# A change to a kernel

A Trainium2 kernel in raw Bass. Each change is traced through the code before it is run; then its result is given, and at the end why.

## The inputs

From the reference program:

~~~python
kernel_name = 'mk_gnn_ffn_d1_gnn_r8_0d09bc'
_drawn_inputs = setup_inputs
def setup_inputs(seed: int=0):
    np.random.seed(seed)
    _w = jnp.asarray
    def _rec_inputs():
        import jax
        import jax.numpy as jnp
        _gk = jax.random.key(seed)
        x = -0.000125 + 0.9999 * jax.random.normal(jax.random.fold_in(_gk, 1), (8192, 512), jnp.float32)
        src = jax.random.randint(jax.random.fold_in(_gk, 2), (131072,), 0, 8192, jnp.int32)
        dst = jax.random.randint(jax.random.fold_in(_gk, 3), (131072,), 0, 8192, jnp.int32)
        _o = jnp.argsort(dst, stable=True)
        src = src[_o]
        dst = dst[_o]
        edge_weight = jax.random.uniform(jax.random.fold_in(_gk, 12), (131072,), jnp.float32, 0.0, 0.999998)
        return (x, src, dst, edge_weight)
    x, src, dst, edge_weight = _rec_inputs()
    def _L0_gnn_setup():
        import jax, jax.numpy as jnp
        import numpy as np
        N_NODES = 8192
        N_EDGES = 65536
        FEAT_DIM = 512
        EMBED_DIM = 512
        key = jax.random.key(seed)
        k1, k2, k3, k4, k5 = jax.random.split(key, 5)
        x = jax.random.normal(k1, (N_NODES, FEAT_DIM), dtype=jnp.float32)
        limit = float(np.sqrt(6.0 / (EMBED_DIM + FEAT_DIM)))
        weight = jax.random.uniform(k2, (EMBED_DIM, FEAT_DIM), dtype=jnp.float32, minval=-limit, maxval=limit)
        row = jax.random.randint(k3, (N_EDGES,), 0, N_NODES, dtype=jnp.int64)
        col = jax.random.randint(k4, (N_EDGES,), 0, N_NODES, dtype=jnp.int64)
        vals = jax.random.uniform(k5, (N_EDGES,), dtype=jnp.float32)
        return {'x': x, 'weight': weight, 'row': row, 'col': col, 'vals': vals}
    _L0_gnn_all = _L0_gnn_setup()
    _L0_gnn_in = {k: v for k, v in _L0_gnn_all.items() if k in ('weight',)}
    del _L0_gnn_all
    def _L0_ffn_setup():
        import jax, jax.numpy as jnp
        import numpy as np
        MARK_AX = 0
        OP_MUL = 1
        OPCODE_BASE = 2
        ALU_LO, ALU_HI = (64, 80)
        AX_CARRY_LO, AX_CARRY_HI = (96, 112)
        OUTPUT_LO, OUTPUT_HI = (128, 144)
        NIB_A, NIB_B, RESULT, OP_START = (0, 1, 2, 3)
        GE_DIM = 160
        N_POS = 8
        N_LAYERS = 7
        OPCODE = 27
        def _decode_nibble(x16):
            return jnp.argmax(x16 > 0.5, axis=-1).astype(x16.dtype)
        key = jax.random.key(seed)
        k1, k2, k3 = jax.random.split(key, 3)
        x_bd = jax.random.uniform(k1, (4, 1024, 512), dtype=jnp.float32)
        W = jax.random.normal(k2, (N_LAYERS, GE_DIM, GE_DIM), dtype=jnp.float32) * 0.05
        b = jax.random.normal(k3, (N_LAYERS, GE_DIM), dtype=jnp.float32) * 0.01
        return {'x_bd': x_bd, 'W': W, 'b': b}
    _L0_ffn_all = _L0_ffn_setup()
    _L0_ffn_in = {k: v for k, v in _L0_ffn_all.items() if k in ('W', 'b')}
    del _L0_ffn_all
    return {'x': x, 'src': src, 'dst': dst, 'edge_weight': edge_weight, 'L0_gnn_weight': _L0_gnn_in['weight'], 'L0_ffn_W': _L0_ffn_in['W'], 'L0_ffn_b': _L0_ffn_in['b']}
def setup_inputs(seed=0):
    import zlib
    import numpy as np
    out = dict(_drawn_inputs(seed))
    spreads = {}
    factors = {}
    for name, (base, spread) in spreads.items():
        noise = np.random.default_rng([zlib.crc32(name.encode()), seed]).standard_normal(out[name].shape)
        drawn = base * np.exp(spread * noise) if base else spread * noise
        out[name] = jnp.asarray(drawn.astype(out[name].dtype))
    for name, factor in factors.items():
        out[name] = (out[name] * factor).astype(out[name].dtype)
    return out
~~~

## The kernel

This version passes the check below. Parts that the changes do not touch are left out, as marked.

~~~python
from contextlib import ExitStack
from itertools import chain, islice
import concourse.bass as bass
from concourse import mybir
F32 = mybir.dt.float32
I32 = mybir.dt.int32
I16 = mybir.dt.int16
BF16 = mybir.dt.bfloat16
ALU = mybir.AluOpType
ACT = mybir.ActivationFunctionType
AX_X = mybir.AxisListType.X
def gnn_ffn(nc, x, src, dst, edge_weight, gnn_w, ffn_w, ffn_b, x_blocks, out):
    P = 128
    N, D = x.shape
    E = src.shape[0]
    T = N // P
    KD = D // P
    PARTS = 4
    NC = E // (P * PARTS)
    NS = NC + T - 1
    NSP = NC + T
    AHEAD = 8
    MORE = 2 * AHEAD
    CH = PARTS * NC
    KEY = 13
    QB = (NC * P).bit_length() - 1
    RING = 10
    KEPT = 32
    STAGED_PARTS = 2
    WIDE = T - KEPT + RING
    SEEDS, OUTS = 3, 3
    XS = 8
    FILLED = 44
    SR = 8
    AGG = 4
    TURN_SLOTS = 6
    FFN_AT = STAGED_PARTS * NC + 64
    LOADS = 16
    FIRST_LOADS = 4
    LT = T // LOADS
    LAST_STEPS = 40
    L, G = ffn_w.shape[0], ffn_w.shape[1]
    GH = G // 2
    GP = 96
    LH = L - 2
    QUARTERS = 4
    QT = T // QUARTERS
    GS = 216
    PASSES = -(-QT * P // GS)
    HOT_TILES = [(h * QT, QT) for h in range(QUARTERS - 1)] + [(T - QT, QT // 2), (T - QT // 2, QT // 2)]
    PIECES = 7
    RANK_BEHIND = (1, 1)
    FAR_BEHIND = 2
    SPREAD_BEHIND = 1
    PACK_BEHIND = 3
    MARK_AX, OP_MUL, OPVAL = 0, 1, 2 + 27
    IN_A, IN_B, IN_OP, RESULT = 0, 1, 3 + 27, 2
    NIB0, OUT0 = 64, 128
    EPS = 1e-5
    MAGIC = float(3 << 22)
    assert N == 1 << KEY and 1 << QB == NC * P and NC + T < D and T == 64 and 32 * PARTS <= P
    def sort_slots():
        yield "pack", 0, 0
        for k in range(1, QB + 1):
            if k > 7:
                yield "turn", k, 0
                for _ in range(TURN_SLOTS):
                    yield "rest", k, 0
                yield "turned", k, 0
            yield "flip", k, 0
            for j in reversed(range(min(k, 7) if k <= 7 else 7, k) if k > 7 else range(k)):
                yield "keys", k, j
                yield "weights", k, j
            if 7 < k < QB:
                yield "turn", k, 1
                for _ in range(TURN_SLOTS):
                    yield "rest", k, 1
                yield "turned", k, 1
                for j in reversed(range(7)):
                    yield "keys", k, j
                    yield "weights", k, j
        yield "index", 0, 0
        yield "source", 0, 0
        for what in ("maxima", "counts", "rows"):
            yield what + " summed", 0, 0
            for _ in range(TURN_SLOTS):
                yield "rest", 0, 0
            yield what, 0, 0
    TURNS = 2 * (QB - 7) - 1
    SORT_SLOTS = list(sort_slots())
    ON_TENSOR = ("turn", "maxima summed", "counts summed", "rows summed")
    assert sum(what == "turn" for what, _, _ in SORT_SLOTS) == TURNS
    assert sum(what == "weights" for what, _, _ in SORT_SLOTS) % 2 == 1
    def plan():
        vector_times = {"pack": 6.0, "flip": 0.3, "keys": 0.65, "weights": 0.65, "turned": 1.9, "maxima": 2.5,
                        "counts": 2.0, "rows": 2.0, "index": 0.4, "source": 0.8}
        turn, tile, start = 0.9, 3.43, 15.5
        vector, tensor, n, behind, inverts, b = 3.0, start, 0, [], [], 0
        end = start + T * tile + turn * (TURNS + 3)
        head, is_open = 0, False
        for g in range(2):
            for at, (what, _, _) in enumerate(SORT_SLOTS):
                if g and vector > end - 12.0 and not is_open:
                    head = at
                    break
                if what in ON_TENSOR:
                    while n < T - 1 and tensor + tile / 2 < vector:
                        tensor, n = tensor + tile, n + 1
                    behind.append((n, g, what))
                    vector = tensor = max(vector, tensor)
                    vector, tensor = vector + turn, tensor + turn
                    is_open = True
                elif what != "rest":
                    is_open = False
                vector += vector_times.get(what, 0.0)
                inverts.append(0)
                while b < LOADS and (vector > start + (b * LT + 1) * tile or what in ON_TENSOR and b <= n // LT):
                    inverts[-1], b = inverts[-1] + 1, b + 1
        inverts[-1] += LOADS - b
        return behind, inverts, head
    LAST = (PARTS - 1) * NS
    TURN_LAYER = [LAST + 20 + 20 * l for l in range(L - 2)]
    READ_LAYER = [at + 10 for at in TURN_LAYER]
    PREPARE = [LAST + NC + (h + 1) * QT for h in range(QUARTERS - 1)]
    RANK = [PREPARE[0] + 12, PREPARE[1] + 14]
    PLACE = [at + 14 for at in RANK]
    FIRST_HOTS = PLACE[0] + 1
    FIRST_PACK = PARTS * NS - 6
    assert READ_LAYER[-1] < PREPARE[0] and PLACE[0] < RANK[1] and PLACE[1] < PARTS * NS
    assert FIRST_HOTS + QT // 2 < FIRST_PACK
    BEHIND_TILE, INVERTS, HEAD = plan()
    HEAD_TURNS = sum(what == "turn" for what, _, _ in SORT_SLOTS[:HEAD])
    def slots_with_steps():
        left = [(g, slot) for g in range(1, PARTS) for slot in SORT_SLOTS[HEAD if g == 1 else 0:]]
        def share(what):
            return {"keys": 1.0, "weights": 0.9, "turned": 0.9, "flip": 0.4, "rest": 0.5}.get(what, 0.7)
        found = [0] * (PARTS * NS)
        for part in range(1, PARTS):
            shares = [share(what) for g, (what, _, _) in left if g == part]
            first, end = max(0, (part - 1) * NS - LAST_STEPS), part * NS - LAST_STEPS
            room, at = (end - first) / sum(shares), 0.0
            for of_one in shares:
                found[first + int(at * room)] += 1
                at += of_one
        return found
    ctx = ExitStack()
    with ctx:
        def sb(name, shape, dt=F32):
            return ctx.enter_context(nc.sbuf_tensor(name, shape, dt))
        def sem(name):
            return ctx.enter_context(nc.semaphore(name))
        h_dram = nc.dram_tensor("h_rows", [N, D], F32, kind="Internal").ap()
        EARLY = 2 * LH * 2 * GP + 4 * GP + 4 * 2 * GS
        AT_S = RING * D
        AT_EARLY = AT_S + SR * P
        AT_IOTA = AT_EARLY + EARLY
        AT_DATA = AT_IOTA + N // 2
        AT_SORT = AT_DATA + PARTS * 3 * NC
        AT_TAB = AT_SORT + 4 * NC
        REGION = AT_TAB + NSP + NC + T
        rows = sb("rows", [P, T * D + REGION])
        x1 = rows[:, 0:T * D].rearrange("p (t f) -> p t f", f=D)
        region = rows[:, T * D:T * D + REGION]
        summed_dram = nc.dram_tensor("summed_rows", [(T - KEPT) * P, D], F32, kind="Internal").ap()
        def carver(start, end):
            at = [start]
            def carve(n, dt=F32):
                at[0] += n
                assert at[0] <= end, (at[0], end)
                v = region[:, at[0] - n:at[0]]
                return v if dt == F32 else v.bitcast(dt)
            return carve
        carve = carver(0, AT_EARLY)
        wT = carve(KD * D).rearrange("p (k f) -> p k f", k=KD)
        all_xT = carve(XS * D)
        xT = all_xT.rearrange("p (s k n) -> p s k n", s=XS, k=KD)
        w_load = all_xT[:, (XS - KD) * D:XS * D].rearrange("p (k f) -> p k f", k=KD)
        carve = carver(AT_EARLY, AT_IOTA)
        h_out = carve(4 * D).rearrange("p (s f) -> p s f", s=4)
        junk = carve(D).bitcast(BF16).rearrange("p (s f) -> p s f", s=2)
        far_f = carve(NC)
        wide_ring = rows[:, KEPT * D:T * D + AT_S].rearrange("p (s f) -> p s f", s=WIDE)
        ring = region[:, 0:AT_S].rearrange("p (s f) -> p s f", s=RING)
        def ring_of(g):
            return (wide_ring, WIDE) if g < STAGED_PARTS else (ring, RING)
        spread = region[:, AT_S:AT_EARLY].rearrange("p (s n) -> p s n", s=SR)
        carve = carver(AT_EARLY, AT_IOTA)
        fwT_area = carve(2 * LH * 2 * GP)
        all_fwT = fwT_area[0:GP, :]
        seed_in = fwT_area[:, 0:SEEDS * D].rearrange("p (s f) -> p s f", s=SEEDS)
        fwT = all_fwT.rearrange("p (h l e) -> p h l e", h=2, l=LH)
        all_fw_in = carve(4 * GP)[0:GP, :]
        fw_in = all_fw_in.rearrange("p (s e) -> p s e", s=2)
        act_area = carve(4 * 2 * GS)
        summed_out = act_area[:, 0:OUTS * D].rearrange("p (s f) -> p s f", s=OUTS)
        act_f = act_area[0:GP, :].rearrange("p (b h n) -> p b h n", b=2, h=2)
        first_hot = act_area.bitcast(BF16).rearrange("p (t n) -> p t n", t=QT)
        fw_load = act_f.rearrange("p b h n -> p (b h n)")[0:GH, 0:2 * LH * G].rearrange("p (h l d) -> p h l d", h=2, l=LH)
        iota_n = region[:, AT_IOTA:AT_DATA].bitcast(I16)
        carve = carver(AT_DATA, AT_SORT)
        parts = [(carve(NC, I32), carve(NC), carve(NC)) for _ in range(PARTS)]
        dst_i, src_f, weight = ([part[i] for part in parts] for i in range(3))
        carve = carver(AT_SORT, AT_TAB)
        keys = [carve(NC), carve(NC)]
        rest = carve(2 * NC)
        swaps = [rest[:, i * NC // 2:(i + 1) * NC // 2].bitcast(I32) for i in range(2)]
        other_weights = rest[:, NC:2 * NC]
        below = other_weights[:, 0:NC // P * T]
        over = rest[0:T, 0:NSP]
        carve = carver(AT_TAB, REGION)
        tile_of = carve(NSP).bitcast(I32)
        chunk_end = carve(NC).bitcast(I32)
        tile_end = carve(T).bitcast(I32)
        carve = carver(0, AT_EARLY)
        two_hots = carve(QT * GS).bitcast(BF16).rearrange("p (s t n) -> p s t n", s=2, t=QT)
        hot = carve(QT * 2 * 16).rearrange("p (t s j) -> p t s j", t=QT, s=2)
        valid = carve(QT)
        f_both = carve(QT)
        f_both_i = carve(3 * QT, I32).rearrange("p (s t) -> p s t", s=3)
        f_pair = carve(2 * QT).rearrange("p (t s) -> p t s", t=QT)
        f_res = carve(4 * GS)[0:1, :].rearrange("p (s n) -> p s n", s=2)
        answer = carve(GS // 2)[0:1, :].bitcast(BF16)
        carve = carver(AT_SORT, AT_TAB)
        packed = carve(2 * GS)[0:PIECES, :].rearrange("p (s n) -> p s n", s=2)
        def slot_hot(h):
            return two_hots[:, h % 2] if h else first_hot
# ... lines 227 to 249 left out
        before = sb("before", [P, P])
# ... lines 251 to 275 left out
        psum = ctx.enter_context(nc.psum_tensor("psum", [P, 8 * D], F32))
        banks = psum[:, 0:AGG * D].rearrange("p (t f) -> p t f", t=AGG)
        def bank(i, n=1):
            return psum[:, i * D:(i + n) * D]
        FAR_BANK, LOW_BANK, KEY_BANK, WEIGHT_BANK = 4, 4, 6, 7
        def ranks(h):
            return bank((7, 7, 6, 4)[h])[:, 0:QT + 1]
        def pack_bank(h):
            return bank(5 + 2 * (h % 2))[0:PIECES, 0:GS]
        spread_bank, out_bank = bank(6)[:, 0:GS], bank(4)[0:1, 0:2 * GS]
        def turned_layer(l):
            return bank(5 + l % 2)[0:GH, 0:2 * G]
# ... lines 288 to 305 left out
        s_wtr, s_wev = sem("w_transposed"), sem("w_evacuated")
        s_mean = sem("x_means_known")
        s_sd, s_rstd = sem("x_deviations"), sem("x_deviations_inverted")
        s_xt = [sem(f"xT_loaded{j}") for j in range(XS // 2)]
        s_mm, s_hev = sem("multiplied"), sem("h_evacuated")
        s_far, s_far_turned, s_far_known = sem("far_column"), sem("far_turned"), sem("far_known")
        s_hst = [sem(f"h_stored{u}") for u in range(4)]
        s_gat = [sem(f"rows_gathered{k}") for k in range(RING)]
        s_landed = sem("chunks_landed")
        s_free = sem("slots_free")
        s_fill = sem("late_rows_filled")
        s_near = sem("needed_rows_stored")
        s_seed_in = [sem(f"seed_rows_loaded{k}") for k in range(SEEDS)]
        s_summed = [sem(f"summed_rows_stored{k}") for k in range(OUTS)]
        s_op = sem("spreads_ready")
        s_done = sem("steps_summed")
        s_seed = sem("banks_seeded")
        s_agg = sem("tiles_added")
        s_fw, s_win, s_fb = sem("ffn_w_loaded"), sem("ffn_in_loaded"), sem("ffn_b_loaded")
        s_fz = sem("ffn_in_cleared")
        s_fwt, s_fwe = sem("ffn_w_transposed"), sem("ffn_w_evacuated")
        s_ev = sem("tile_steps")
        s_norm = sem("normalise_steps")
        s_gain = sem("gain_and_shift_ready")
        s_alldev = sem("all_deviations")
        s_seq = sem("place_steps")
        s_y = sem("outputs_but_one_hots")
        s_ln = sem("answer_steps")
        s_mark = sem("marks_ready")
        s_rank2 = sem("quarter_ranked")
        s_place = sem("quarter_placed")
        s_hotf = sem("slot_hots_ready")
        s_pk = sem("features_packed_psum")
        s_pke = sem("features_packed")
        s_fs = [sem(f"layer_half{h}_summed") for h in range(2)]
        s_fa = [sem(f"layer_half{h}_ready") for h in range(2)]
        s_res = sem("results_summed")
        s_sp = sem("answers_spread")
        s_spe = sem("answers_picked")
        s_more = sem("further_passes_known")
        s_hot = sem("one_hots_added")
        s_out = sem("stored")
        r_hotf, r_pk, r_pke = sem("further_hots_ready"), sem("further_packed_psum"), sem("further_packed")
        r_fs = [sem(f"further_half{h}_summed") for h in range(2)]
        r_fa = [sem(f"further_half{h}_ready") for h in range(2)]
        r_res, r_ln, r_answer = sem("further_summed"), sem("further_steps"), sem("further_answers")
        r_sp, r_added, r_out = sem("further_spread"), sem("further_added"), sem("further_stored")
        block = ctx.enter_context(nc.Block())
        def counters(eng, *names):
            found = [ctx.enter_context(eng.register(name)) for name in names]
            for register in found:
                eng.reg_mov(register, 0)
            return found
        def ranges(g, i):
            first, last = max(0, i - NC + 1), min(T - 1, i)
            return ({"min_val": g * T + 1 + first, "max_val": g * T + 1 + last},
                    {"min_val": g * NC + 1 + i - last, "max_val": g * NC + 1 + i - first})
        def not_below_zero(eng, loaded, wanted):
            for of, to in zip(loaded, wanted):
                eng.reg_alu(to, of, 0, ALU.max)
        def row_of(g):
            return slice(32 * g, 32 * g + 1)
        SORT_STEPS = {"pack": 3, "flip": 1, "keys": 3, "weights": 2}
        BY_SCALAR = (TURNS, HEAD_TURNS) + (0,) * (PARTS - 2)
        def weights_of(g):
            return other_weights, weight[g]
        def progress(turn):
            steps = turns = buffer = 0
            for what, _, _ in SORT_SLOTS:
                if what == "turn":
                    if turns == turn:
                        break
                    turns += 1
                steps += SORT_STEPS.get(what, 0)
                buffer ^= what == "weights"
            return steps, buffer
        @block.sync
        def _(sp):
            def load_edges(g):
                for to, given, done_by in zip((src_f[g].bitcast(I32), dst_i[g], weight[g]), (src, dst, edge_weight), s_edge[g]):
                    sp.dma_start(to, given.rearrange("(g p t) -> g p t", g=PARTS, p=P)[g]).then_inc(done_by, 16)
            def load_x(i):
                n = T // LOADS
                sp.dma_start(x1[:, i * n:(i + 1) * n, :],
                             x[i * n * P:(i + 1) * n * P, :].rearrange("(t p) f -> p t f", p=P)).then_inc(s_x[i], 16)
            def load_pair(b):
                if b >= XS // 2:
                    sp.wait_ge(s_mm, 2 * b - XS + 2)
                elif 2 * b >= XS - KD:
                    sp.wait_ge(s_wtr, KD)
                j = b % (XS // 2)
                sp.dma_start(xT[:, 2 * j:2 * j + 2, :, :].rearrange("p s k n -> p s (k n)"),
                             x_blocks[2 * b:2 * b + 2, :, :].rearrange("t p f -> p t f")).then_inc(s_xt[j], 16)
            sp.dma_start(w_load, gnn_w.rearrange("(k p) f -> p k f", p=P)).then_inc(s_w, 16)
            load_edges(0)
            for i in range(FIRST_LOADS):
                if i < 2:
                    load_pair(i)
                load_x(i)
            for b in range(2, XS // 2):
                load_pair(b)
            to_fill = iter(range(FILLED, T, 2))
            more_x, more_edges = iter(range(FIRST_LOADS, LOADS)), iter(range(1, PARTS))
            for n in range(T):
                if n >= FILLED:
                    sp.wait_ge(s_fill, 16 * ((n - FILLED) // 2 + 1))
                sp.wait_ge(s_hev, n + 1)
                sp.dma_start(h_dram[n * P:(n + 1) * P, :], h_out[:, n % 4, :]).then_inc(s_hst[n % 4], 16)
                if n % 2:
                    if n // 2 + XS // 2 < T // 2:
                        load_pair(n // 2 + XS // 2)
                    late = next(to_fill, None) if n >= 2 * (LOADS - FIRST_LOADS) else None
                    if late is not None:
                        sp.dma_start(h_dram[late * P:(late + 2) * P, :], x[late * P:(late + 2) * P, :]).then_inc(s_fill, 16)
                    continue
                i = next(more_x, None)
                if i is not None:
                    load_x(i)
                    continue
                g = next(more_edges, None)
                if g is not None:
                    load_edges(g)
            def load_ffn():
                sp.wait_ge(s_fz, 3)
                for k in range(OUTS):
                    sp.wait_ge(s_summed[k], 16 * len(range(k, STAGED_PARTS * (T - KEPT), OUTS)))
                for h in range(2):
                    sp.dma_start(fw_load[:, h, :, :], ffn_w[1:L - 1, h * GH:(h + 1) * GH, :].rearrange("l e d -> e l d")
                                 ).then_inc(s_fw, 16)
                    yield
                with nc.allow_non_contiguous_dma(reason="columns of the first layer, and the biases: a few hundred words"):
                    for r, s, c in ((0, 0, IN_A), (2, 0, IN_B), (1, 1, IN_A), (3, 1, IN_B),
                                    *((r, s, IN_OP) for r in range(4, PIECES) for s in range(2))):
                        for h in range(2):
                            sp.dma_start(fw_in[r:r + 1, s, h * GP:h * GP + GH], ffn_w[0:1, h * GH:(h + 1) * GH, c]
                                         ).then_inc(s_win, 16)
                            yield
                    for h in range(2):
                        e = slice(h * GH, (h + 1) * GH)
                        sp.dma_start(bias[0:GH, h, :], ffn_b[0:L - 1, e].rearrange("l e -> e l")).then_inc(s_fb, 16)
                        yield
                        sp.dma_start(fw_out[0:GH, h:h + 1], ffn_w[L - 1, RESULT:RESULT + 1, e].rearrange("a e -> e a")
                                     ).then_inc(s_fb, 16)
                        yield
                    sp.dma_start(b_out[:, :], ffn_b[L - 1:L, RESULT:RESULT + 1]).then_inc(s_fb, 16)
            def landed(c):
                sp.wait_ge(s_gat[c % RING], 16 * (c // RING + 1))
                sp.sem_inc(s_landed, 1)
            ffn = load_ffn()
            for c in range(CH):
                landed(c)
                if c >= FFN_AT and c % 2 == 0:
                    next(ffn, None)
            out_v = out.rearrange("(t p) f -> p t f", p=P)
            late = OUT0 + 32
            def store_hots(h):
                for k, (first, n) in enumerate(HOT_TILES):
                    if first // QT == h:
                        sp.wait_ge(s_hot, k + 1)
                        sp.dma_start(out_v[:, first:first + n, OUT0:late], x1[:, first:first + n, OUT0:late]).then_inc(s_out, 16)
            for h in range(QUARTERS):
                t = slice(h * QT, (h + 1) * QT)
                sp.wait_ge(s_y, (h + 1) * QT)
                sp.dma_start(out_v[:, t, late:D], x1[:, t, late:D]).then_inc(s_out, 16)
                sp.dma_start(out_v[:, t, 0:OUT0], x1[:, t, 0:OUT0]).then_inc(s_out, 16)
                if h:
                    store_hots(h - 1)
            go, = counters(sp, "sp_more")
            sp.wait_ge(s_more, 1)
            sp.reg_load(go, more)
            store_hots(QUARTERS - 1)
            with sp.If_ne(go, 0):
                sp.wait_ge(r_added, 1)
                for h in range(QUARTERS):
                    t = slice(h * QT, (h + 1) * QT)
                    sp.dma_start(out_v[:, t, OUT0:late], x1[:, t, OUT0:late]).then_inc(r_out, 16)
                sp.wait_ge(r_out, 16 * QUARTERS)
            sp.wait_ge(s_out, 16 * (2 * QUARTERS + len(HOT_TILES)))
        @block.gpsimd
        def _(pool):
            pool.iota(iota_p[:, :], [[1, P]], base=0, channel_multiplier=0,
                      allow_small_or_imprecise_dtypes=True).then_inc(s_const, 1)
            pool.iota(part_i[:, :], [[0, 1]], base=0, channel_multiplier=1).then_inc(s_const, 1)
            pool.iota(iota_n, [[1, N]], base=0, channel_multiplier=0,
                      allow_small_or_imprecise_dtypes=True).then_inc(s_const, 1)
            pool.memset(ones[:, :], 1.0).then_inc(s_const, 1)
            pool.wait_ge(s_const, 4)
            pool.affine_select(out=ident[:, :], in_=ones[:, :], compare_op=ALU.is_equal, fill=0.0, base=0,
                               pattern=[[1, P]], channel_multiplier=-1).then_inc(s_const, 1)
            pool.affine_select(out=before[:, :], in_=ones[:, :], compare_op=ALU.is_gt, fill=0.0, base=0,
                               pattern=[[1, P]], channel_multiplier=-1).then_inc(s_const, 1)
            pool.iota(rev[:, :], [[0, 4], [-1, 16]], base=16, channel_multiplier=0,
                      allow_small_or_imprecise_dtypes=True).then_inc(s_const, 1)
            ends = counters(pool, *[f"chunk_end{k}" for k in range(MORE)])
            ended, far_read, far = counters(pool, "chunk_ended", "rows_read", "rows_wanted")
            held = [None]
            def slot_free(c):
                g, i = divmod(c, NC)
                if held[0] != c // MORE:
                    pool.wait_ge(s_tab, g + 1)
                    pool.reg_load(ends, chunk_end[row_of(g), i // MORE * MORE:(i // MORE + 1) * MORE])
                    held[0] = c // MORE
                not_below_zero(pool, ends[i % MORE:i % MORE + 1], [ended])
                pool.wait_ge(s_done, ended)
                pool.sem_inc(s_free, 1)
            def near_rows_stored():
                pool.wait_ge(s_far_known, 1)
                pool.reg_load(far_read, far_i[0:1, 1:2])
                pool.reg_alu(far, far_read, 0, ALU.max)
                for u in range(4):
                    pool.wait_ge(s_hst[u], far)
                    pool.sem_inc(s_near, 1)
            for c in range(CH):
                g, i = divmod(c, NC)
                into, n_slots = ring_of(g)
                if c >= n_slots:
                    slot_free(c - n_slots)
                if c >= RING:
                    pool.wait_ge(s_gat[c % RING], 16 * (c // RING))
                if i == 0:
                    pool.wait_ge(s_index, g + 1)
                if c == 0:
                    pool.wait_ge(s_sd, LOADS)
                    near_rows_stored()
                if c + 1 == T - KEPT:
                    pool.wait_ge(s_mm, T)
                if c == NC:
                    for u in range(4):
                        pool.wait_ge(s_hst[u], 16 * (T // 4))
                pool.indirect_dma_start(
                    into[:, (c + 1) % n_slots, :], None, h_dram,
                    bass.IndirectOffsetOnAxis(ap=dst_i[g][:, i:i + 1], axis=0),
                ).then_inc(s_gat[c % RING], 16)
            for h in range(QUARTERS):
                pool.wait_ge(s_mark, h + 1)
                for n in range(h * QT, (h + 1) * QT):
                    pool.tensor_scalar(x1[:, n, :], x1[:, n, :], gain[:, n:n + 1], shift[:, n:n + 1],
                                       ALU.mult, ALU.add).then_inc(s_y, 1)
        @block.scalar
        def _(act):
            act.preload_act_table(ACT.Sqrt)
            act.wait_ge(s_w, 16)
            sums = [0]
            def row_sum(a, func, bias, into):
                if sums[0] > 1:
                    act.wait_ge(s_sum, sums[0] - 1)
                act.activation(junk[:, sums[0] % 2, :], a, func, bias=bias, accum_out=into).then_inc(s_sum, 1)
                sums[0] += 1
            for k in range(KD):
                row_sum(w_load[:, k, :], ACT.Copy, 0.0, w_sum[:, k:k + 1])
            act.wait_ge(s_sum, sums[0])
            act.activation(w_sum[:, KD:2 * KD], w_sum[:, 0:KD], ACT.Copy, scale=-1.0 / D).then_inc(s_wmean, 1)
            act.wait_ge(s_wmean, 1)
            for k in range(KD // 2):
                act.activation(w_load[:, k, :], w_load[:, k, :], ACT.Identity, bias=w_sum[:, KD + k:KD + k + 1]
                               ).then_inc(s_wc, 1)
            def x_sums(n):
                act.wait_ge(s_x[n // LT], 16)
                row_sum(x1[:, n, :], ACT.Copy, 0.0, x_sum[:, n:n + 1])
            def x_means(b):
                act.wait_ge(s_sum, sums[0])
                act.activation(x_neg[:, b * LT:(b + 1) * LT], x_sum[:, b * LT:(b + 1) * LT], ACT.Copy, scale=-1.0 / D
                               ).then_inc(s_mean, 1)
                act.wait_ge(s_mean, b + 1)
            def x_squares(n):
                row_sum(x1[:, n, :], ACT.Square, x_neg[:, n:n + 1], x_sq[:, n:n + 1])
            def x_deviations(b):
                act.wait_ge(s_sum, sums[0])
                act.activation(x_sd[:, b * LT:(b + 1) * LT], x_sq[:, b * LT:(b + 1) * LT], ACT.Sqrt, bias=eps[:, 0:1],
                               scale=1.0 / D).then_inc(s_sd, 1)
            def w_out(k):
                act.wait_ge(s_wtr, k + 1)
                act.activation(wT[:, k, :], bank(k), ACT.Copy).then_inc(s_wev, 1)
            def h_rows_out(n):
                act.wait_ge(s_mm, n + 1)
                if n % LT == 0:
                    act.wait_ge(s_rstd, n // LT + 1)
                if n >= 4:
                    act.wait_ge(s_hst[n % 4], 16 * (n // 4))
                act.activation(h_out[:, n % 4, :], bank(n % 4), ACT.Copy, scale=x_rstd[:, n:n + 1]).then_inc(s_hev, 1)
            turned_out = [0, 0]
            def turn_out(g):
                turn = turned_out[g]
                turned_out[g] += 1
                buffer = progress(turn)[1]
                act.wait_ge(s_turn_k[g], turn + 1)
                act.activation(keys[buffer], turned_keys, ACT.Copy).then_inc(s_key_in[g], 1)
                act.wait_ge(s_turn_w[g], turn + 1)
                act.activation(weights_of(g)[buffer], turned_weights, ACT.Copy).then_inc(s_wgt_in[g], 1)
            def turns_out(n):
                for tile, g, what in BEHIND_TILE:
                    if tile == n and what == "turn":
                        turn_out(g)
            def statistics():
                for b in range(LOADS):
                    for n in range(b * LT, (b + 1) * LT):
                        x_sums(n)
                        yield
                    x_means(b)
                    yield
                    for n in range(b * LT, (b + 1) * LT):
                        x_squares(n)
                        yield
                    x_deviations(b)
                    yield
            known = statistics()
            def some_statistics(units):
                for _ in range(units):
                    next(known, None)
            act.wait_ge(s_v, 1)
            for k in range(KD):
                w_out(k)
            some_statistics(2 * LT + 2)
            for n in range(T):
                h_rows_out(n)
                turns_out(n)
                some_statistics(4)
            OUTSIDE = T - KEPT
            def outside(u):
                g, n = divmod(u, T)
                return g * OUTSIDE + n - KEPT if n >= KEPT else None
            def load_seed(k):
                g, n = divmod(k, OUTSIDE)
                if g > STAGED_PARTS:
                    return
                mine = slice(n * P, (n + 1) * P)
                if g:
                    stored = k - OUTSIDE
                    act.wait_ge(s_summed[stored % OUTS], 16 * (stored // OUTS + 1))
                act.dma_start(seed_in[:, k % SEEDS, :], summed_dram[mine, :] if g else x[KEPT * P:, :][mine, :]
                              ).then_inc(s_seed_in[k % SEEDS], 16)
            def seed(u):
                if u >= AGG:
                    act.wait_ge(s_agg, u - AGG + 1)
                k = outside(u)
                given = x1[:, u % T, :]
                if k is not None and u // T <= STAGED_PARTS:
                    act.wait_ge(s_seed_in[k % SEEDS], 16 * (k // SEEDS + 1))
                    given = seed_in[:, k % SEEDS, :]
                act.activation(bank((u + 1) % AGG), given, ACT.Copy).then_inc(s_seed, 1)
            def seed_read(u):
                k = outside(u)
                if k is not None and u // T <= STAGED_PARTS:
                    act.wait_ge(s_seed, u + 1)
                    load_seed(k + SEEDS)
            def add_up(u, n):
                act.wait_ge(s_done, ended[0])
                k = outside(u)
                if k is not None and u // T < STAGED_PARTS:
                    if k >= OUTS:
                        act.wait_ge(s_summed[k % OUTS], 16 * (k // OUTS))
                    act.activation(summed_out[:, k % OUTS, :], bank((u + 1) % AGG), ACT.Copy).then_inc(s_agg, 1)
                else:
                    act.activation(x1[:, n, :], bank((u + 1) % AGG), ACT.Copy).then_inc(s_agg, 1)
            def put_by(u):
                k = outside(u)
                if k is not None and u // T < STAGED_PARTS:
                    n = k % OUTSIDE
                    act.wait_ge(s_agg, u + 1)
                    act.dma_start(summed_dram[n * P:(n + 1) * P, :], summed_out[:, k % OUTS, :]
                                  ).then_inc(s_summed[k % OUTS], 16)
            def read_pack(h):
                act.wait_ge(s_pk, h + 1)
                act.activation(packed[:, h % 2, :], pack_bank(h), ACT.Copy).then_inc(s_pke, 1)
            ends = counters(act, *[f"tile_end{k}" for k in range(AHEAD)])
            ended = counters(act, "tile_ended")
            act.wait_ge(s_hev, T)
            for u in range(AGG):
                seed(u)
            for u in range(4):
                act.wait_ge(s_hst[u], 16 * (T // 4))
            for k in range(SEEDS):
                load_seed(k)
            for u in range(PARTS * T):
                g, n = divmod(u, T)
                if n == 0:
                    act.wait_ge(s_tab, g + 1)
                if n % AHEAD == 0:
                    act.reg_load(ends, tile_end[row_of(g), n:n + AHEAD])
                not_below_zero(act, ends[n % AHEAD:n % AHEAD + 1], ended)
                act.wait_ge(s_const, 7)
                if g < PARTS - 1:
                    add_up(u, n)
                else:
                    act.wait_ge(s_done, ended[0])
                    act.activation(x1[:, n, :], bank((u + 1) % AGG), ACT.Copy, accum_out=all_sum[:, n:n + 1]).then_inc(s_agg, 1)
                if u + AGG < PARTS * T:
                    seed(u + AGG)
                    seed_read(u + AGG - 1)
                    put_by(u)
                if g == PARTS - 1:
                    act.wait_ge(s_agg, u + 1)
                    if n:
                        act.wait_ge(s_ev, 2 * n)
                    act.activation(neg_mean[:, :], all_sum[:, n:n + 1], ACT.Copy, scale=-1.0 / D).then_inc(s_ev, 1)
                    act.wait_ge(s_ev, 2 * n + 1)
                    act.activation(bank(LOW_BANK), x1[:, n, :], ACT.Square, bias=neg_mean[:, 0:1],
                                   accum_out=all_sq[:, n:n + 1]).then_inc(s_ev, 1)
                    if n == T - 2:
                        read_pack(0)
                    if n % QT == QT - 1:
                        quarter = slice(n + 1 - QT, n + 1)
                        act.wait_ge(s_ev, 2 * n + 2)
                        act.activation(all_sd[:, quarter], all_sq[:, quarter], ACT.Sqrt, bias=eps[:, 0:1], scale=1.0 / D
                                       ).then_inc(s_alldev, 1)
            act.wait_ge(s_fb, 16 * 5)
            for h in range(QUARTERS):
                for l in range(L - 1):
                    for e in range(2):
                        act.wait_ge(s_fs[e], h * (L - 1) + l + 1)
                        act.activation(act_f[:, l % 2, e, :], bank(2 * (l % 2) + e)[0:GP, 0:2 * GS], ACT.Relu,
                                       bias=bias[:, e, l:l + 1]).then_inc(s_fa[e], 1)
# ... lines 718 to 737 left out
        def _(dve):
            steps = [0]
            def step(ins):
                steps[0] += 1
                ins.then_inc(s_v, 1)
                dve.wait_ge(s_v, steps[0])
# ... lines 744 to 753 left out
                def both(a, j):
                    return a.rearrange("p (b s d) -> p b s d", s=2, d=1 << (j if j < 7 else j - 7))
                def pairs(a, j):
                    return both(a, j)[:, :, 0, :], both(a, j)[:, :, 1, :]
                def single(a, j):
                    return a.rearrange("p (b d) -> p b d", d=1 << (j if j < 7 else j - 7))
# ... lines 760 to 880 left out
            def invert(b):
                dve.wait_ge(s_sd, b + 1)
                dve.reciprocal(x_rstd[:, b * LT:(b + 1) * LT], x_sd[:, b * LT:(b + 1) * LT]).then_inc(s_rstd, 1)
                inverted[0] += 1
# ... lines 885 to 911 left out
            def read_layer(l):
                dve.wait_ge(s_fz, 4)
                dve.wait_ge(s_fwt, l + 1)
                dve.tensor_copy(fwT[0:GH, :, l, :].rearrange("p h (s e) -> p h s e", s=2)[:, :, :, 0:GH],
                                turned_layer(l).rearrange("p (h s e) -> p h s e", h=2, s=2)).then_inc(s_fwe, 1)
            seq = [0]
            def done(ins):
                seq[0] += 1
                ins.then_inc(s_seq, 1)
                dve.wait_ge(s_seq, seq[0])
            def prepare(h):
                t = slice(h * QT, (h + 1) * QT)
                def wide(a, n):
                    return a[:, t].unsqueeze(2).to_broadcast([P, QT, n])
# ... lines 926 to 964 left out
            def place_quarter(h):
                t = slice(h * QT, (h + 1) * QT)
                dve.wait_ge(s_rank2, h + 1)
                dve.scalar_tensor_tensor(slot_of[:, t], ranks(h)[:, 0:QT], 1.0, marked[:, t], ALU.add, ALU.mult)
                done(dve.tensor_scalar(filled[:, h:h + 1], ranks(h)[0:1, QT:QT + 1], 1.0 / GS, None, ALU.mult))
                dve.tensor_scalar(active[:, h, :], iota_p[0:1, 0:PASSES], filled[:, h:h + 1], None, ALU.is_lt
                                  ).then_inc(s_place, 1)
                dve.wait_ge(s_place, h + 1)
            def hot_of_tile(h, i, hots):
                n = h * QT + i
                return dve.tensor_scalar(hots[:, i, :], iota_n[:, 1:GS + 1], slot_of[:, n:n + 1], None, ALU.is_equal)
            def slot_hots(h):
                for i in range(QT):
                    last = hot_of_tile(h, i, slot_hot(h))
                    if i == QT - 1:
                        last.then_inc(s_hotf, 1)
                    if i % 2:
                        yield
            prepared = [prepare(h) for h in range(QUARTERS)]
            first_hots = slot_hots(0)
            def beside_last_walk(at):
                for l in range(LH):
                    if at == READ_LAYER[l]:
                        read_layer(l)
                if at == PREPARE[0]:
                    dve.memset(zeros[:, :], 0.0)
                    dve.memset(ones_b[:, :], 1.0)
                    done(dve.memset(upto[:, :, :], 0.0))
                for h in range(len(PREPARE)):
                    if at >= PREPARE[h]:
                        next(prepared[h], None)
                for h in range(len(PLACE)):
                    if at == PLACE[h]:
                        place_quarter(h)
                if at >= FIRST_HOTS:
                    next(first_hots, None)
            dve.wait_ge(s_mm, T)
            following = chain(second, *[sort_edges(g) for g in range(2, PARTS)])
            for at, slots in enumerate(slots_with_steps()):
                build(*divmod(at, NS))
                for _ in range(slots):
                    next(following)
                if at >= LAST:
                    beside_last_walk(at)
                if at == SR:
                    dve.wait_ge(s_sd, LOADS)
                    for u in range(4):
                        dve.wait_ge(s_hst[u], 16 * (T // 4))
                    for cleared in (all_fw_in, bias.rearrange("p h l -> p (h l)"), fw_out[:, :]):
                        dve.memset(cleared, 0.0).then_inc(s_fz, 1)
                if at == LAST + SR + 1:
                    dve.wait_ge(s_seed, (STAGED_PARTS + 1) * T)
                    dve.memset(all_fwT, 0.0).then_inc(s_fz, 1)
            def answers(settle, wanted):
                settle(dve.tensor_scalar(f_res[:, 0, :], out_bank, b_out[:, 0:1], MAGIC, ALU.add, ALU.add))
                settle(dve.tensor_scalar(f_res[:, 1, :], f_res[:, 0, :], MAGIC, 0.0, ALU.subtract, ALU.max))
                settle(dve.tensor_scalar(f_res[:, 0, :], f_res[:, 1, :], 15.0, None, ALU.min))
                dve.scalar_tensor_tensor(answer, f_res[:, 0, GS:2 * GS], 16.0, f_res[:, 0, 0:GS], ALU.mult, ALU.add
                                         ).then_inc(wanted, 1)
            def known_slots(first, n):
                t = slice(first, first + n)
                dve.tensor_scalar(valid[:, 0:n], slot_of[:, t], GS + 0.5, None, ALU.is_lt)
            def pick(first, n, unread):
                for i in range(n):
                    last = dve.scalar_tensor_tensor(unread[:, i, :], iota_n[:, 1:GS + 1], slot_of[:, first + i:first + i + 1],
                                                    spread_bank, ALU.is_equal, ALU.mult, accum_out=f_both[:, i:i + 1])
                return last
            def nibble_hots(first, n, settle):
                t = slice(first, first + n)
                dve.scalar_tensor_tensor(valid[:, 0:n], slot_of[:, t], 0.5, valid[:, 0:n], ALU.is_gt, ALU.mult)
                settle(dve.tensor_copy(f_both_i[:, 0, 0:n], f_both[:, 0:n]))
                dve.tensor_scalar(f_both_i[:, 1, 0:n], f_both_i[:, 0, 0:n], 15, None, ALU.bitwise_and)
                settle(dve.tensor_scalar(f_both_i[:, 2, 0:n], f_both_i[:, 0, 0:n], 4, None, ALU.arith_shift_right))
                settle(dve.scalar_tensor_tensor(f_pair[:, 0:n, :].rearrange("p t s -> p s t"), f_both_i[:, 1:3, 0:n], 1.0,
                                                valid[:, 0:n].unsqueeze(1).to_broadcast([P, 2, n]), ALU.add, ALU.mult))
                settle(dve.tensor_tensor(hot[:, 0:n].rearrange("p t s j -> p (t s) j"),
                                         iota_p[:, 1:17].unsqueeze(1).to_broadcast([P, 2 * n, 16]),
                                         f_pair[:, 0:n, :].rearrange("p t s -> p (t s)").unsqueeze(2).to_broadcast([P, 2 * n, 16]),
                                         ALU.is_equal))
            def add_pairs(first, n):
                t = slice(first, first + n)
                return dve.scalar_tensor_tensor(x1[:, t, OUT0:OUT0 + 32], hot[:, 0:n].rearrange("p t s j -> p t (s j)"), 2.0,
                                                x1[:, t, OUT0:OUT0 + 32], ALU.mult, ALU.add)
# ... lines 1048 to 1079 left out
            def again(ins):
                ins.then_inc(r_ln, 1)
                dve.reg_add(settled, settled, 1)
                dve.wait_ge(r_ln, settled)
# ... lines 1084 to 1106 left out
        def _(pe):
            pe.wait_ge(s_const, 5)
            def turn_w():
                pe.wait_ge(s_wc, KD)
                for k in range(KD):
                    for j in range(KD):
                        last = pe.transpose(bank(k)[:, j * P:(j + 1) * P], w_load[:, j, k * P:(k + 1) * P], ident[:, :])
                    last.then_inc(s_wtr, 1)
            def multiply(n):
                pe.wait_ge(s_xt[n // 2 % (XS // 2)], 16 * (n // XS + 1))
                if n < 4:
                    pe.wait_ge(s_wev, KD)
                else:
                    pe.wait_ge(s_hev, n - 3)
                for k in range(KD):
                    last = pe.matmul(bank(n % 4), xT[:, n % XS, k, :], wT[:, k, :], start=(k == 0), stop=(k == KD - 1))
                last.then_inc(s_mm, 1)
# ... lines 1124 to 1138 left out
            def turn_maxima(g):
                steps, buffer = progress(TURNS)
                pe.wait_ge(s_sort[g], steps)
                for b in range(NC // P):
                    last = pe.transpose(bank(KEY_BANK)[:, b * P:(b + 1) * P], keys[buffer][:, b * P:(b + 1) * P], ident[:, :])
                last.then_inc(s_stair[g], 1)
            def sum_counts(g):
                pe.wait_ge(s_fin[g], 2)
                blocks = NC // P
                for b in range(blocks):
                    pe.matmul(counted[:, 0:T], ones[:, :], below[:, b * T:(b + 1) * T],
                              start=(b == 0), stop=(b == blocks - 1))
                for b in range(blocks):
                    last = pe.matmul(counted[0:T, T:T + 1], below[:, b * T:(b + 1) * T], ones[:, 0:1],
                                     start=(b == 0), stop=(b == blocks - 1))
                last.then_inc(s_stair[g], 1)
            def sum_rows(g):
                buffer = progress(TURNS)[1]
                pe.wait_ge(s_fin[g], 3)
                pe.matmul(turned_keys, ones[0:T, :], over[:, 0:NC], start=True, stop=True)
                pe.matmul(counted[:, 0:T], ones[0:T, :], over[:, NC:NSP], start=True, stop=True)
                pe.matmul(turned_weights, ones[0:T - 1, :], keys[1 - buffer][0:T - 1, :],
                          start=True, stop=True).then_inc(s_stair[g], 1)
# ... lines 1162 to 1181 left out
            def turn_layer(l):
                pe.wait_ge(s_fw, 32)
                if l >= 2:
                    pe.wait_ge(s_fwe, l - 1)
                for d in range(2):
                    for e in range(2):
                        o = d * G + e * GH
                        last = pe.transpose(turned_layer(l)[:, o:o + GH], fw_load[:, e, l, d * GH:(d + 1) * GH],
                                            ident[0:GH, 0:GH])
                last.then_inc(s_fwt, 1)
            def rank_quarter(h):
                t = slice(h * QT, (h + 1) * QT)
                pe.wait_ge(s_mark, h + 1)
                if h:
                    pe.wait_ge(s_place, h)
                if h == 3:
                    pe.wait_ge(s_ln, 1)
                pe.matmul(ranks(h), ones[:, :], upto[:, h, :], start=True, stop=False)
                pe.matmul(ranks(h)[:, 0:QT], before[:, :], marked[:, t], start=False, stop=True).then_inc(s_rank2, 1)
            def sum_pack(h, hots, into):
                for i in range(QT):
                    last = pe.matmul(into, f_in[:, h * QT + i, 0:PIECES], hots[:, i, :], start=(i == 0), stop=(i == QT - 1))
                return last
            def pack_quarter(h):
                pe.wait_ge(s_hotf, h + 1)
                if h == 0:
                    pe.wait_ge(s_fwe, LH)
                elif h == 1:
                    pe.wait_ge(s_place, 2)
                else:
                    pe.wait_ge(s_pke, h - 1)
                sum_pack(h, slot_hot(h), pack_bank(h)).then_inc(s_pk, 1)
# ... lines 1214 to 1216 left out
            def add_step(g, i):
# ... lines 1218 to 1229 left out
                pe.wait_ge(s_seed, tile_wanted)
                landed_in, n_slots = ring_of(g)
                pe.matmul(banks[:, bass.ds(pe.snap(tile_wanted) % AGG, 1), :].rearrange("p t f -> p (t f)"),
                          spread[:, slot % SR, :],
                          landed_in[:, bass.ds(pe.snap(chunk_wanted) % n_slots, 1), :].rearrange("p s f -> p (s f)"),
                          start=False, stop=True, skip_group_check=True).then_inc(s_done, 1)
            following = chain.from_iterable(((g, what) for what, _, _ in SORT_SLOTS[HEAD if g == 1 else 0:])
                                            for g in range(1, PARTS))
            for at, slots in enumerate(slots_with_steps()):
                add_step(*divmod(at, NS))
                for of_part, what in islice(following, slots):
                    of_sort(of_part, what)
                for l in range(LH):
                    if at == TURN_LAYER[l]:
                        turn_layer(l)
                for h in range(len(RANK)):
                    if at == RANK[h]:
                        rank_quarter(h)
                if at == FIRST_PACK:
                    pack_quarter(0)
            assert turned == [TURNS] * PARTS
            half_rows = [slice(e * GP, (e + 1) * GP) for e in range(2)]
            def halves(l):
                return [bank(2 * (l % 2) + e)[0:GP, 0:2 * GS] for e in range(2)]
            def first_layer(e, of_pass):
                for s in range(2):
                    last = pe.matmul(halves(0)[e][:, s * GS:(s + 1) * GS], fw_in[0:PIECES, s, half_rows[e]], packed[:, of_pass, :],
                                     start=True, stop=True)
                return last
            def layer(l, d, e):
                return pe.matmul(halves(l)[e], fwT[:, d, l - 1, half_rows[e]], act_f[:, (l - 1) % 2, d, :],
                                 start=(d == 0), stop=(d == 1))
            def last_layer():
                for d in range(2):
                    last = pe.matmul(out_bank, fw_out[:, d:d + 1], act_f[:, (L - 2) % 2, d, :],
                                     start=(d == 0), stop=(d == 1))
                return last
            def spread_answers():
                return pe.matmul(spread_bank, ones_b[:, :], answer, start=True, stop=True)
            def begin_pass(h):
                pe.wait_ge(s_pke, h + 1)
                for e in range(2):
                    first_layer(e, h % 2).then_inc(s_fs[e], 1)
            def spread_quarter(h):
                pe.wait_ge(s_ln, h + 1)
                if h:
                    pe.wait_ge(s_spe, h)
                else:
                    pe.wait_ge(s_place, 3)
                spread_answers().then_inc(s_sp, 1)
# ... lines 1280 to 1339 left out
_INS = ["x", "src", "dst", "edge_weight", "L0_gnn_weight", "L0_ffn_W", "L0_ffn_b"]
def kernel(**inputs):
# ... lines 1342 to 1347 left out
    for name in _INS:
        a = _np.ascontiguousarray(inputs[name])
        arrays[f"in_{name}"] = a
        args.append(nc.dram_tensor(f"in_{name}", a.shape, _mybir.dt.from_np(a.dtype), kind="ExternalInput").ap())
# ... lines 1352 to 1355 left out
    args.append(nc.dram_tensor("in_x_blocks", blocks.shape, _mybir.dt.from_np(blocks.dtype), kind="ExternalInput").ap())
    args.append(nc.dram_tensor("out_0", inputs["x"].shape, _mybir.dt.float32, kind="ExternalOutput").ap())
# ... lines 1358 to 1361 left out
~~~

## The check

Each version is built for the chip and then run in the instruction-level simulator with its race detector on. The run must end, and the outputs must be finite and agree with the reference within bounds. A version can fail by a data race, a semaphore race, a deadlock, NaN or inf, wrong values, a read of memory that it has not written, or a refusal by the build. The simulator fills memory that was never written with NaN and refuses most reads of bytes that still belong to an earlier tile. The race detector takes semaphore waits and drains, with what follows from them, as order. Queue order serves between TensorE's matmuls and transposes, except in the row-tile case below; on another engine it does not order a compute instruction's write after an earlier compute instruction's read, whatever the distance. It also counts as data races, when nothing orders them, two engines on one PSUM bank and 32-partition quadrant, reads included; two matmuls from different row tiles of one tiling mode into one bank and quadrant; and two Pool instructions in which different Q7 cores both read or both write the same 16 partitions, the cores being counted from each operand's start partition. A wait on an engine's compute instruction covers its earlier compute instructions. Most reads of SBUF or PSUM bytes last written under another tensor's name are refused, padding included.

## Change 1, to the kernel above

~~~diff
--- before.py
+++ after.py
@@ -26,7 +26,7 @@
     QB = (NC * P).bit_length() - 1
     RING = 10
     KEPT = 32
-    STAGED_PARTS = 2
+    STAGED_PARTS = 1
     WIDE = T - KEPT + RING
     SEEDS, OUTS = 3, 3
     XS = 8
~~~

### Trace

1. One hunk: `STAGED_PARTS` goes from 2 to 1. It reaches `ring_of` (which of `wide_ring` and `ring` a part gathers into), `FFN_AT`, `outside`/`load_seed`/`seed`/`add_up`/`put_by` (`summed_dram`, `seed_in`, `summed_out`, `s_summed`), `load_ffn`'s waits, and the `s_seed` wait before `dve.memset(all_fwT, 0.0)`.

2. Numbers: E = 131072, so NC = 131072/(128·4) = 256, T = 64, NS = 319, CH = 1024, RING = 10, WIDE = 64−32+10 = 42. `FFN_AT` falls from 576 to 320. No tensor size depends on the constant, so no space sum changes.

3. Staging counts. Is `s_summed` still met? Part 0 stores 32 outside tiles, k = 0..31. `load_seed` for g = 1 waits `16 * (stored // OUTS + 1)` with stored 0..31. The last waits are 16·11 for k = 0 and 1 and 16·10 for k = 2, and `len(range(k, 32, 3))` gives 11, 11, 10. The producer and both consumers agree.

4. Seeds in parts 1 and 2. For u = 96 (part 1, tile 32), `seed` takes `seed_in` because u // T = 1 <= 1, and `add_up` writes `x1[:, 32, :]` because 1 < 1 is false. For u = 160, `x1` is seeded, behind `act.wait_ge(s_agg, u - AGG + 1)`, which covers the write at u = 96. That closes.

5. Does `add_up` at u = 96 overwrite wide slot 0, which held part 0 rows? `act.wait_ge(s_done, ended[0])` there needs part 1 steps, which come after all 319 steps of part 0 on TensorE, and those are its readers. Closed.

6. `load_ffn` starts at c = 320 and waits for all of `s_summed`. Could SyncE stall the steps by this? Gather 320 itself waits for chunk 310's end, so part 0 is summed by then; the stores need no later chunk. `fw_load` in `act_area` is written after those stores. `all_fwT` is cleared after `s_seed` reaches 128, by when the `seed_in` readers are done. These close.

7. Change of rings on the Pool queue. `ring` is the last ten slots of `wide_ring`: `wide_ring` starts at KEPT·D and holds 32 tiles of `x1` first, so ring slot r is wide slot 32+r. A chunk c lands in slot (c+1) % n_slots. Question: does `slot_free(c - n_slots)` still cover the previous holder where the ring narrows?

8. Before the change the switch was at c = 512. Ring slot 513 % 10 = 3 is wide 35, last held by c+1 = 497, c = 496; the wait is on chunk 502, which covers it. Wide 32..41 last held chunks 493..502, all at or below 502, so every trip was closed.

9. After the change the switch is at c = 256. 256 % 42 = 4, so wide slots 32..41 last held c+1 = 242..251, chunks 241..250. Trips:
   - c = 256: ring slot 257 % 10 = 7, wide 39, last holder c+1 = 249, chunk 248. The wait is `slot_free(246)`.
   - c = 257: wide 40, holder chunk 249, wait on 247.
   - c = 258: wide 41, holder chunk 250, wait on 248.
   - c = 259: ring slot 0, wide 32, holder chunk 241, wait on 249; covered.
   Three gathers therefore write slots two chunks before their readers are waited for.

10. Does another wait close it? For c = 256 the code also has `pool.wait_ge(s_gat[c % RING], 16 * (c // RING))`, which shows that gather 246 landed. `s_index` at 2 comes from part 1's sort, whose slots `slots_with_steps` places before step 319−40 = 279, while chunk 248 is read near step 248+61. The `s_hst` waits concern stores of h. `s_tab` at 1 is old. None covers the matmul on chunk 248, whose read is `landed_in[:, bass.ds(pe.snap(chunk_wanted) % n_slots, 1), :]`. Its `s_done` increment comes after that of chunk 246.

11. `build` and the start of `add_step` are partly left out, but a wait on TensorE or VectorE cannot hold back the Pool gather. The exact filling of `chunk_end` is unseen; its use is the end of the named chunk. The Trainium skill's DMA page has the issuing sequencer wait on a semaphore before dispatch, with the engines themselves waiting on none, so nothing later holds this write.

12. Forecast: the gather of chunk 256 writes the bytes of chunk 248 with no order against TensorE's read of them, on every schedule. Wrong sums could follow if the write lands early, but the race detector meets the unordered pair first. The staging counts and `load_ffn` hold.

Verdict before the run: it fails with a data race (chance of passing: 4 in 100).

### Result

The version failed with a data race.

~~~text
RaceCondition: Single-core race (core 0)
WRITE(rows) without proper synchronization with prior op WRITE(rows) that updates rows_gathered8 to 400, but this WRITE only waited on rows_gathered8 >= 384. Both are SDMA packets (numbered per (queue, engine) ring, over the whole run, in the order their producers registered them): prior is packets on SWDGE queue 0 (qPoolDynamic) engines 0,1,2,3,4,5,6,7,8,9,10,11,12,13,14,15 (#248 on engine 0); current is packets on SWDGE queue 0 (qPoolDynamic) engines 0,1,2,3,4,5,6,7,8,9,10,11,12,13,14,15 (#256 on engine 0): same ring (engine 0), but no packet from #248 up to (not including) #256 carries DMB  [cut]
Prior Instruction I-4091 :  PL DMACopy out=[dt.float32@rows_set+36352:[[51776, 128], [1, 512]]] in=[dt.float32@h_rows_set:[[512, 8192], [1, 512]], dt.int32@rows_set+47288:[[51776, 128], [1, 1]], R[Pool_last_index_4089]] queue=qPoolDynamic mode=Copy oob_is_err=True cce_op=AluOpType.bypass single_packet=False ant_dge_precooked=False  update:S[rows_gathered8]+=16
Current Instruction I-4156 :  PL DMACopy out=[dt.float32@rows_set+36352:[[51776, 128], [1, 512]]] in=[dt.float32@h_rows_set:[[512, 8192], [1, 512]], dt.int32@rows_set+47808:[[51776, 128], [1, 1]], R[Pool_last_index_4154]] queue=qPoolDynamic mode=Copy oob_is_err=True cce_op=AluOpType.bypass single_packet=False ant_dge_precooked=False  update:S[rows_gathered6]+=16
~~~

## Trying a fix

Step 9 found it: the write at 36352 = 64·512 + 7·512 is ring slot 7, wide slot 39, and `rows_gathered8` at 400 = 16·25 is chunk 248. Gather 256, though, waits for chunk 246. Gathers 256 to 258 must wait for their slots' true last holders.

~~~diff
--- before.py
+++ after.py
@@ -509,4 +509,7 @@
                 pool.wait_ge(s_done, ended)
                 pool.sem_inc(s_free, 1)
+            def place(c):
+                n_slots = ring_of(c // NC)[1]
+                return (c + 1) % n_slots + (T - KEPT if n_slots == RING else 0)
             def near_rows_stored():
                 pool.wait_ge(s_far_known, 1)
@@ -520,5 +523,5 @@
                 into, n_slots = ring_of(g)
                 if c >= n_slots:
-                    slot_free(c - n_slots)
+                    slot_free(max([c - n_slots] + [b for b in range(c) if place(b) == place(c)]))
                 if c >= RING:
                     pool.wait_ge(s_gat[c % RING], 16 * (c // RING))
~~~

Gathers 256, 257 and 258 now wait for chunks 248, 249 and 250; every other wait stays as it was, and `s_free` still rises once per call. Those chunks belong to part 0, so none needs gather 256, and no deadlock follows. All three ends lie in the register block 240 to 255. The end of a chunk orders both its landing and its TensorE read. The left-out start of `add_step` and a fault hidden behind the first remain risks. Chance of passing: 86 in 100.

The patched version passed the check.

The run confirms that waiting for chunks 248 to 250 before gathers 256 to 258 ends the reported race, in the simulator only; the patched version was not run on a chip. The patch cures the fault and keeps one staged part. Only the waits of those three gathers differ; gather 259, which waits for chunk 249, now also stands behind gather 258's wait for chunk 250 on Pool. That a chunk's end covers its landing and its read rests on the left-out start of `add_step` and the left-out filling of `chunk_end`, and the pass agrees.

## Why change 1 failed

The rule is in the message and on the DMA page of the Trainium skill: the queue alone does not order a DMA's write after an earlier DMA's write. The later one must be issued after a wait or an explicit drain that covers the first one's completion, directly or through another engine, as the wait on `s_done` does here. Before the change, `slot_free(c - n_slots)` named a chunk no earlier than the slot's last holder even at the switch of rings, so its wait on `s_done` covered that holder. A chip is exposed too, since TensorE's read of chunk 248 is equally unguarded; the damage was not run.

The trace in hindsight. The verdict was right. Step 9 decided it, by finding the last holder of each ring slot. Step 12 names the wrong first pair: it has the gather of chunk 256 unordered "against TensorE's read of them" and says "the race detector meets the unordered pair first". The message pairs two writes, gather 248 and gather 256, and the missing wait is the same one. Step 11 rested partly on left-out lines: the filling of `chunk_end` is unseen, and the result agrees with its reading. Its claim that a wait on TensorE "cannot hold back the Pool gather" is false: `slot_free` waits on `s_done`, which TensorE's steps raise, so a wait ahead of a counted step does hold the gather back. The message shows that no such wait covered the landing of gather 248. Step 1 lists `outside`, which does not read `STAGED_PARTS`, and leaves out `seed_read`, which does; nothing in the verdict turns on it. The patched version keeps one staged part and passes, which supports steps 3 to 6 in the simulator only. The trace named no second fault.

To carry over. When a change moves the point where one ring gives way to another over the same bytes, compute the last holder of each reused slot by address, and check that some wait orders the new write after that holder's landing and its last read.
